# A change to a kernel

A Trainium2 kernel in Tile for eight cores. Each change is traced through the code before it is run; then its result is given, and at the end why.

## The inputs

From the reference program:

~~~python
kernel_name = 'mk_adaln_d1_jaxref_r4_f7cf9a'
~~~

The reference program's inputs, by name, type and shape, before any split over the cores:

~~~text
L0_attn_x: bfloat16 [4, 1024, 512]
L0_attn_ln1_g: bfloat16 [512]
L0_attn_ln1_b: bfloat16 [512]
L0_attn_ln2_g: bfloat16 [512]
L0_attn_ln2_b: bfloat16 [512]
L0_attn_tm_w: bfloat16 [512]
L0_attn_tm_u: bfloat16 [512]
L0_attn_tm_mu_r: bfloat16 [512]
L0_attn_tm_mu_k: bfloat16 [512]
L0_attn_tm_mu_v: bfloat16 [512]
L0_attn_tm_Wr: bfloat16 [512, 512]
L0_attn_tm_Wk: bfloat16 [512, 512]
L0_attn_tm_Wv: bfloat16 [512, 512]
L0_attn_tm_Wout: bfloat16 [512, 512]
L0_attn_cm_mu_r: bfloat16 [512]
L0_attn_cm_mu_k: bfloat16 [512]
L0_attn_cm_Wr: bfloat16 [512, 512]
L0_attn_cm_Wk: bfloat16 [512, 512]
L0_attn_cm_Wv: bfloat16 [512, 512]
L0_ffn_Wr: bfloat16 [8, 512]
L0_ffn_Wg: bfloat16 [8, 352, 512]
L0_ffn_Wu: bfloat16 [8, 352, 512]
L0_ffn_Wd: bfloat16 [8, 512, 352]
L0_ffn_Wsg: bfloat16 [704, 512]
L0_ffn_Wsu: bfloat16 [704, 512]
L0_ffn_Wsd: bfloat16 [512, 704]
L0_c: bfloat16 [4, 512]
L0_wmod: bfloat16 [512, 3072]
~~~

## The kernel

This version passes the check below. Parts that the changes do not touch are left out, as marked.

~~~python
import concourse.bass as bass
import concourse.tile as tile
from concourse import mybir
from concourse.libnrt import PhysicalAddress
from concourse.replica_groups import get_dma_mask_from_physical, logical_to_physical_core_id
BF = mybir.dt.bfloat16
F16 = mybir.dt.float16
F32 = mybir.dt.float32
I32 = mybir.dt.int32
U16 = mybir.dt.uint16
ALU = mybir.AluOpType
ACTF = mybir.ActivationFunctionType
AXX = mybir.AxisListType.X
ET = mybir.EngineType
AX = ("core_a", "core_b", "hbm")
AB = ("core_a", "core_b")
EPS = 1e-5
GROUPS = [list(range(8))]
R = 126
FT = [(0, 128), (128, 128), (256, 96)]
TW = ("tm_Wr", "tm_Wk", "tm_Wv", "tm_Wout", "cm_Wr", "cm_Wk", "cm_Wv")
def input_shard_spec():
    s = {"L0_attn_x": (AB, None, None), "L0_c": (AB, None)}
    for w in TW:
        s["L0_attn_" + w] = (AB, "hbm")
    for w in ("Wg", "Wu", "Wd"):
        s["L0_ffn_" + w] = (AX, None, None)
    s["L0_ffn_Wsg"] = ("hbm", AB)
    s["L0_ffn_Wsu"] = ("hbm", AB)
    s["L0_ffn_Wsd"] = (AB, "hbm")
    return s
def kernel(tc, ins, outs):
    nc = tc.nc
    out = outs[0]
# ... lines 35 to 41 stand in the diff
        pool = lambda n, b=1: es.enter_context(tc.sbuf_pool(name=n, bufs=b))
        cp, wp, ap_, kp = pool("const"), pool("wts"), pool("act"), pool("work", 2)
        ps = es.enter_context(tc.psum_pool(name="ps", bufs=3))
        pt_cm = tc.psum_pool(name="pt", bufs=1)
        pt = pt_cm.__enter__()
        ep_cm = tc.sbuf_pool(name="early", bufs=1)
        ep = ep_cm.__enter__()
# ... lines 49 to 68 stand in the diff
        for i, v in enumerate(vecA):
            SP.dma_start(out=vrowA[i:i + 1, :], in_=A(v)[:].unsqueeze(0))
        SP.dma_start(out=vrowA[6:8, :], in_=xin[0, bass.ds((pid % 2) * 510, 2), :])
        for i in range(3, 7):
            SP.dma_start(out=nat1[:, i, :], in_=A(TW[i])[:, :])
        vrowB = ep.tile([12, 512], BF, name="vrowB")
        for i, v in enumerate(vecB):
            SP.dma_start(out=vrowB[i:i + 1, :], in_=A(v)[:].unsqueeze(0))
        SP.dma_start(out=vrowB[4:12, :], in_=Fw("Wr")[:, :])
        ns = ap_.tile([128, 2052], BF, tag="xa", name="ns")
        natg = ns[:, 0:768].rearrange("p (i f n) -> p i f n", i=2, f=3)
        natsd = ns[:, 768:1120]
        for i, w in enumerate(("Wsg", "Wsu")):
            SP.dma_start(out=natg[:, i, 0:2, :], in_=Fw(w)[0:256, :].rearrange("(a p) n -> p a n", p=128))
            SP.dma_start(out=natg[0:96, i, 2, :], in_=Fw(w)[256:352, :])
        SP.dma_start(out=natsd, in_=Fw("Wsd")[:, :])
        natm = ep.tile([128, 2, 3, 512], BF, name="natm")
        natd = ap_.tile([128, 2052], BF, tag="h2T", name="natd")[:, 0:1408].rearrange("p (a n) -> p a n", a=4)
        for i, w in enumerate(("Wg", "Wu")):
            SP.dma_start(out=natm[:, i, 0:2, :], in_=Fw(w)[0, 0:256, :].rearrange("(a p) n -> p a n", p=128))
            SP.dma_start(out=natm[0:96, i, 2, :], in_=Fw(w)[0, 256:352, :])
        SP.dma_start(out=natd, in_=Fw("Wd")[0, :, :].rearrange("(a p) n -> p a n", p=128))
        ident = cp.tile([128, 128], BF, name="ident")
        G.memset(ident[:], 0.0)
        G.affine_select(out=ident[:], in_=ident[:], compare_op=ALU.not_equal, fill=1.0, base=0,
                        pattern=[[-1, 128]], channel_multiplier=1)
        mhalf = cp.tile([128, 8], F32, name="mhalf")
        G.memset(mhalf[:], -0.5)
        onesm = cp.tile([128, 128], F32, name="onesm")
        G.memset(onesm[:], 1.0 / 512)
        mtab = cp.tile([128, 8], F32, name="mtab")
        G.memset(mtab[:], 0.0)
        G.memset(mtab[:, 1:8:2], 1.0)
        maskc = cp.tile([128, 1], F32, name="maskc")
# ... lines 103 to 108 stand in the diff
                        pattern=[[1, 128]], channel_multiplier=-1)
        io = lambda t, pat, **kw: G.iota(t, pat, allow_small_or_imprecise_dtypes=True, **kw)
# ... lines 111 to 117 stand in the diff
        io(it64[:], [[1, 64]], base=0, channel_multiplier=0)
        val4 = cp.tile([128, 2], F32, name="val4")
        io(val4[:], [[512, 2]], base=0, channel_multiplier=4)
        pidx = cp.tile([128, 1], I32, name="pidx")
        io(pidx[:], [[0, 1]], base=0, channel_multiplier=1)
        plo = cp.tile([128, 2], I32, name="plo")
        V.tensor_scalar(plo[:, 0:1], pidx[:], 15, None, ALU.bitwise_and)
        V.tensor_scalar(plo[:, 1:2], pidx[:], 4, None, ALU.arith_shift_right)
        plof = cp.tile([128, 2], F32, name="plof")
        V.tensor_copy(plof[:], plo[:])
        Qm = cp.tile([128, 128], F16, name="Qm")
        V.tensor_scalar(Qm[:], it16[:].rearrange("p a b -> p (a b)"), plof[:, 0:1], None, ALU.is_equal)
        R8 = cp.tile([128, 8], F32, name="R8")
        V.tensor_scalar(R8[:], iota8[:], plof[:, 1:2], None, ALU.is_equal)
        src1 = ep.tile([128, 3, 256], BF, name="src1")
        src2 = ep.tile([128, 4, 256], BF, name="src2")
        src3 = ep.tile([128, 1088], BF, name="src3")
        src4 = ep.tile([128, 4352], BF, name="src4")
        dst1 = wp.tile([128, 8, 768], BF, name="dst1")
        dst2 = wp.tile([128, 8, 1024], BF, name="dst2")
        dst3 = wp.tile([128, 8, 1088], BF, name="dst3")
        dst4 = wp.tile([128, 8, 4352], BF, name="dst4")
# ... lines 140 to 145 left out
        def src_2():
            p = tp()
            for i in range(4):
                for j in range(2):
                    PE.transpose(p[:, (i * 2 + j) * 128:(i * 2 + j + 1) * 128], nat1[:, 3 + i, j * 128:(j + 1) * 128], ident[:])
            S.copy(src2[:].rearrange("p a b -> p (a b)"), p[:])
        def src_3():
            p = tp()
            for i in range(2):
                for f, (f0, fn) in enumerate(FT):
                    PE.transpose(p[:, i * 352 + f0:i * 352 + f0 + fn], natg[0:fn, i, f, :], ident[0:fn, 0:fn])
            S.copy(src3[:, 0:704], p[:, 0:704])
            p = tp()
            for f, (f0, fn) in enumerate(FT):
                PE.transpose(p[0:fn, f * 128:(f + 1) * 128], natsd[:, f0:f0 + fn], ident[:])
            S.copy(src3[:, 704:960], p[:, 0:256])
            S.copy(src3[0:96, 960:1088], p[0:96, 256:384])
        def src_4():
            for i in range(2):
                for k2_ in range(2):
                    p = tp()
                    for kk in range(2):
                        k = k2_ * 2 + kk
                        for f, (f0, fn) in enumerate(FT):
                            PE.transpose(p[:, kk * 352 + f0:kk * 352 + f0 + fn], natm[0:fn, i, f, k * 128:(k + 1) * 128], ident[0:fn, 0:fn])
                    S.copy(src4[:, i * 1408 + k2_ * 704:i * 1408 + (k2_ + 1) * 704], p[:, 0:704])
            for f, (f0, fn) in enumerate(FT):
                p = tp()
                for dt in range(4):
                    PE.transpose(p[0:fn, dt * 128:(dt + 1) * 128], natd[:, dt, f0:f0 + fn], ident[:])
# ... lines 176 to 181 stand in the diff
        vcB = cp.tile([128, 4, 4], F32, name="vcB")
        wrT = cp.tile([128, 4, 8], BF, name="wrT")
        pv = tp()
# ... lines 185 to 200 stand in the diff
                return vcA[:, k, i:i + 1]
# ... lines 202 to 218 stand in the diff
        def lhs2(w, ct, dt):
            o = w * 256 + (ct % 2) * 128
            return dst2[:, dt * 2 + ct // 2, o:o + 128]
        def row2(w, ct):
# ... lines 223 to 228 stand in the diff
        V.tensor_mul(sc[:], sg[:], ccol[:])
        scb = cp.tile([128, 4, 128], BF, name="scb")
        V.tensor_copy(scb[:], sc[:].unsqueeze(2).to_broadcast([128, 4, 128]))
        def mod_row(src):
            p = mm()
            for k in range(4):
                PE.matmul(p[:], scb[:, k, :], src[:, k, :], start=(k == 0), stop=(k == 3))
            return p
        def mod_cols(dst, src):
            p = mm()
            for j in range(4):
                for k in range(4):
                    PE.matmul(p[:, j:j + 1], src[:, k, j * 128:(j + 1) * 128], sc[:, k:k + 1], start=(k == 0), stop=(k == 3))
# ... lines 242 to 262 stand in the diff
            V.tensor_mul(e[:, :, n:2 * n], e[:, :, 0:n], e[:, :, 0:n])
            p = mm()
            for k in range(4):
                PE.matmul(p[:, 0:2 * n], onesm[:], e[:, k, 0:2 * n], start=(k == 0), stop=(k == 3))
            m = kp.tile([128, 4], F32, tag="hm_", name="hm_")
            V.tensor_copy(m[:, 0:2 * n], p[:, 0:2 * n])
            q = kp.tile([128, 2], F32, tag="hq", name="hq")
            V.tensor_mul(q[:, 0:n], m[:, 0:n], m[:, 0:n])
            V.tensor_sub(q[:, 0:n], m[:, n:2 * n], q[:, 0:n])
            G.tensor_scalar(q[:, 0:n], q[:, 0:n], EPS, None, ALU.add)
            G.tensor_tensor(q[:, 0:n], q[:, 0:n], mhalf[:, 0:n], ALU.pow)
            z = kp.tile([128, 4, 2], F32, tag="hz", name="hz")
            V.tensor_sub(z[:, :, 0:n], src, m[:, 0:n].unsqueeze(1).to_broadcast([128, 4, n]))
            V.tensor_mul(dst, z[:, :, 0:n], q[:, 0:n].unsqueeze(1).to_broadcast([128, 4, n]))
        def transposed(pz, z, u):
            for k in range(4):
                PE.transpose(pz[:, k * 256 + u * 128:k * 256 + (u + 1) * 128], z[:, k * 128:(k + 1) * 128], ident[:])
        h_sb = ap_.tile([128, 4, 512], BF, tag="h_sb", name="h_sb")
        hT = ap_.tile([128, 4, 514], BF, tag="hT", name="hT")
        xrk = big(0)[:].rearrange("p (a k n) -> p a k n", a=2, k=4)
        xvr = big(1)[:].rearrange("p (a k n) -> p a k n", a=2, k=4)
        xr, xk, xv, rw = xrk[:, 0], xrk[:, 1], xvr[:, 0], xvr[:, 1]
# ... lines 285 to 301 stand in the diff
        def halo1():
            zt = cp.tile([128, 4, 2], F32, name="zt")
            halo_norm(zt[:], vcA[:, :, 6:8], 2)
            V.tensor_mul(zt[:], zt[:], mcol[:, 4:8].unsqueeze(2).to_broadcast([128, 4, 2]))
            V.tensor_add(hraw[:], zt[:], mcol[:, 0:4].unsqueeze(2).to_broadcast([128, 4, 2]))
            halo_norm(zt[:], hraw[:], 2)
            V.tensor_mul(zt[:], zt[:], vcA[:, :, 0:1].to_broadcast([128, 4, 2]))
            V.tensor_add(zt[:], zt[:], vcA[:, :, 1:2].to_broadcast([128, 4, 2]))
            V.tensor_scalar(hT[:, :, 0:2], zt[:], maskc[:], None, ALU.mult)
        def mixes(dsts, srcT, mus, lo, n, soff):
            dl = kp.tile([128, 4, 258], BF, tag="dl", name="dl")
            for k in range(4):
                cur, prv = srcT[:, k, lo + soff:lo + soff + n], srcT[:, k, lo + soff - 1:lo + soff - 1 + n]
                V.tensor_sub(dl[:, k, 0:n], cur, prv)
                for d, mu in zip(dsts, mus):
                    V.scalar_tensor_tensor(d[:, k, lo:lo + n], dl[:, k, 0:n], vc(mu, k), prv, ALU.mult, ALU.add)
        def s1b(g):
            lo, n = (0, 257) if g == 0 else (257, 256)
            mixes((xr, xk, xv), hT, ("tm_mu_r", "tm_mu_k", "tm_mu_v"), lo, n, 1)
            for dt in range(4):
                pr, pk, pv_ = mm(), mm(), ma()
                for w, (p, src) in enumerate(((pr, xr), (pk, xk), (pv_, xv))):
# ... lines 324 to 326 left out
                S.activation(rs_[:, 0:n], pr[:, 0:n], ACTF.Sigmoid)
                ks_ = kp.tile([128, 257], BF, tag="sk", name="sk")
                S.activation(ks_[:, 0:n], pk[:, 0:n], ACTF.Sigmoid, bias=ub[:, dt:dt + 1])
                vs_ = kp.tile([128, 257], BF, tag="sv", name="sv")
                V.tensor_mul(vs_[:, 0:n], pv_[:, 0:n], ks_[:, 0:n])
                V.tensor_mul(rw[:, dt, lo:lo + n], vs_[:, 0:n], rs_[:, 0:n])
            if g == 0:
                p = mm()
                for dt in range(4):
                    for ct in range(4):
                        PE.matmul(p[:, dt:dt + 1], lhs2(0, ct, dt), rw[:, ct, 0:1], start=(ct == 0), stop=(ct == 3))
                xah = cp.tile([128, 4, 1], F32, name="xah")
                V.tensor_add(xah[:, :, 0], hraw[:, :, 1], p[:, 0:4])
                zh = cp.tile([128, 4, 1], F32, name="zh")
                halo_norm(zh[:], xah[:], 1)
                V.tensor_mul(zh[:], zh[:], vcB[:, :, 0:1])
                V.tensor_add(zh[:], zh[:], vcB[:, :, 1:2])
                V.tensor_scalar(h2T[:, :, 0:1], zh[:], maskc[:], None, ALU.mult)
            pz = tp()
            for u in range(2):
                tt = g * 2 + u
                p = ma()
# ... lines 349 to 369 stand in the diff
                t = lp.tile([128, 4, 512], BF, tag="wmx", name="wmx")
# ... lines 371 to 377 stand in the diff
                    mod_cols(mcol[:, 4 + 4 * i:8 + 4 * i], t)
            gbc = cp.tile([128, 4], BF, name="gbc")
            mod_cols(gbc[:], wms[3])
            clampg(mcol[:, 16:20], gbc[:], [128, 4])
            V.tensor_scalar(mcol[:, 12:16], mcol[:, 12:16], 1.0, None, ALU.add)
        k2 = ap_.tile([128, 4, 514], BF, tag="hT", name="k2")
        def s2(g):
            lo = g * 256
            mixes((xr, xk), h2T, ("cm_mu_r", "cm_mu_k"), lo, 256, 1)
            for dt in range(4):
                p = mm()
                for ct in range(4):
                    PE.matmul(p[:, 0:256], lhs2(2, ct, dt), xk[:, ct, lo:lo + 256], start=(ct == 0), stop=(ct == 3))
                rk = kp.tile([128, 256], BF, tag="rk", name="rk")
                S.activation(rk[:], p[:, 0:256], ACTF.Relu)
                V.tensor_mul(k2[:, dt, lo:lo + 256], rk[:], rk[:])
            pz = tp()
            for u in range(2):
                tt = g * 2 + u
                tk = slice(tt * 128, (tt + 1) * 128)
                p = ma()
                for ct in range(4):
                    PE.matmul(r4(p), xr[:, ct, tk], row2(1, ct), start=(ct == 0), stop=(ct == 3))
                r2 = kp.tile([128, 512], BF, tag="r2", name="r2")
                S.activation(r2[:], p[:], ACTF.Sigmoid)
# ... lines 403 to 418 stand in the diff
        def router(g):
            hm = hms[g]
            t_ = lambda shape, dt_, name: ap_.tile(shape, dt_, name=f"{name}{g}")
            p = mm()
            for u in range(2):
                for k in range(4):
                    PE.matmul(p[:, u * 8:u * 8 + 8], hm[:, u * 128:(u + 1) * 128, k], wrT[:, k, :], start=(k == 0), stop=(k == 3))
            lg = t_([128, 2, 8], F32, "lg")
# ... lines 427 to 434 left out
            M = t_([128, 2, 2, 8], BF, "M")
            for c in range(2):
                V.tensor_tensor(M[:, c], iota8[:].unsqueeze(1).to_broadcast([128, 2, 8]),
                                ixf[:, :, c:c + 1].to_broadcast([128, 2, 8]), ALU.is_equal)
            Ms = t_([128, 2, 8], BF, "Ms")
            V.tensor_add(Ms[:], M[:, 0], M[:, 1])
# ... lines 441 to 448 left out
            cnt = t_([128, 9], F32, "cnt")
            V.tensor_scalar(cnt[:, 0:8], posn[:, 16:24], 1.0, float(R), ALU.max, ALU.min)
            V.reduce_max(cnt[:, 8:9], posn[:, 16:24], axis=AXX)
            cnti = t_([128, 9], I32, "cnti")
            V.tensor_copy(cnti[:], cnt[:])
            ov = t_([128, 16], F32, "ov")
            V.tensor_scalar(ov[:], posn[:, 0:16], R - 0.5, 4096.0, ALU.is_ge, ALU.mult)
            V.tensor_add(ov[:], ov[:], posn[:, 0:16])
            pb = t_([128, 2, 8], F32, "pb")
            V.tensor_add(pb[:], ov[:].rearrange("p (u e) -> p u e", u=2), base128[:].unsqueeze(1).to_broadcast([128, 2, 8]))
            sm_ = t_([128, 2, 2, 8], F32, "smk")
            for c in range(2):
                V.tensor_mul(sm_[:, c], M[:, c], pb[:])
            sl = t_([128, 4], F32, "sl")
            V.reduce_sum(sl[:], sm_[:].rearrange("p c u e -> p (c u) e"), axis=AXX)
            si = t_([128, 3, 4], I32, "si")
            V.tensor_copy(si[:, 0], sl[:])
# ... lines 466 to 468 left out
            V.tensor_copy(sf[:], si[:, 1:3])
            p = mm()
            for c in range(2):
                for u in range(2):
                    j = c * 2 + u
                    a = kp.tile([128, 128], BF, tag="dA", name="dA", bufs=4)
                    V.tensor_scalar(a[:], it16[:].rearrange("p a b -> p (a b)"), sf[:, 0, j:j + 1], None, ALU.is_equal)
                    b = kp.tile([128, 64], BF, tag="dB", name="dB", bufs=4)
# ... lines 477 to 483 stand in the diff
            idx = t_([128, 96], U16, "idx")
            V.tensor_copy(idx[:], p[:, 0:96])
            d = t_([128, 2, 8], F32, "dd")
            V.tensor_sub(d[:], m8[:], m8[:, :, 0:1].to_broadcast([128, 2, 8]))
            e1 = t_([128, 2, 8], F32, "e1")
            e2 = t_([128, 2, 8], F32, "e2")
            S.activation(e1[:], d[:], ACTF.Sigmoid)
            S.activation(e2[:], d[:], ACTF.Sigmoid, scale=-1.0)
            V.reciprocal(e2[:], e2[:])
            V.tensor_mul(e1[:], e1[:], e2[:])
            sm2 = t_([128, 2], F32, "sm2")
            V.reduce_sum(sm2[:], e1[:], axis=AXX)
# ... lines 496 to 507 stand in the diff
                V.tensor_mul(wg[:], r["M"][:, 1], r["w"][:, :, 1:2].to_broadcast([128, 2, 8]))
                V.tensor_add(wf[:], wf[:], wg[:])
                acc = fp.tile([128, 2, 512], F32, tag="wmx", name="acc")
                V.memset(acc[:], 0.0)
                for e in range(8):
                    gu = fp.tile([128, 3, 256], BF, tag="fgu", name="fgu")
                    for f, (f0, fn) in enumerate(FT):
                        pg, pu = mm(), mm()
                        for k in range(4):
                            PE.matmul(pg[0:fn, 0:256], dst4[:, e, k * 352 + f0:k * 352 + f0 + fn], hm[:, :, k], start=(k == 0), stop=(k == 3))
                        for k in range(4):
                            PE.matmul(pu[0:fn, 0:256], dst4[:, e, 1408 + k * 352 + f0:1408 + k * 352 + f0 + fn], hm[:, :, k], start=(k == 0), stop=(k == 3))
                        sl = fp.tile([128, 256], BF, tag="fsl", name="fsl")
                        S.activation(sl[0:fn, :], pg[0:fn, 0:256], ACTF.Silu)
                        V.tensor_mul(gu[0:fn, f, :], sl[0:fn, :], pu[0:fn, 0:256])
                    for u in range(2):
                        p = mm()
                        for f, (f0, fn) in enumerate(FT):
                            PE.matmul(p[:], gu[0:fn, f, u * 128:(u + 1) * 128], dst4[0:fn, e, 2816 + f * 512:2816 + (f + 1) * 512], start=(f == 0), stop=(f == 2))
# ... lines 527 to 533 stand in the diff
            gu = late.tile([128, 2, 3, 256], BF, tag="sgu", name=f"sgu{g}")
            for hh in range(2):
                for f, (f0, fn) in enumerate(FT):
                    pp = mm()
                    for j in range(2):
                        for k in range(4):
                            PE.matmul(pp[0:fn, j * 256:(j + 1) * 256], dst3[:, k * 2 + hh, j * 352 + f0:j * 352 + f0 + fn], hm[:, :, k], start=(k == 0), stop=(k == 3))
                    sl = late.tile([128, 256], BF, tag="sl", name="sl", bufs=2)
                    S.activation(sl[0:fn, :], pp[0:fn, 0:256], ACTF.Silu)
                    V.tensor_mul(gu[0:fn, hh, f, :], sl[0:fn, :], pp[0:fn, 256:512])
            for u in range(2):
                tt = g * 2 + u
                p = mm()
                for hh in range(2):
                    for f, (f0, fn) in enumerate(FT):
                        PE.matmul(r4(p), gu[0:fn, hh, f, u * 128:(u + 1) * 128], dst3[0:fn, hh:8:2, 704 + f * 128:704 + (f + 1) * 128],
                                  start=(hh == 0 and f == 0), stop=(hh == 1 and f == 2))
                t = kp.tile([128, 512], BF, tag="t2", name="t2")
                V.tensor_mul(t[:], p[:], gb[:])
# ... lines 553 to 564 stand in the diff
                PE.move_shape([r0, r1], [[(4, n)], [(1, n)]])
                pg, pu, py = banks[2 * (e % 2)], banks[2 * (e % 2) + 1], banks[4]
                for j, p in enumerate((pg, pu)):
                    for f, (f0, fn) in enumerate(FT):
# ... lines 569 to 575 stand in the diff
                V.tensor_mul(gu[:].rearrange("p f n -> p (f n)"), sl[:], pu[:, 0:3 * R])
                for dt in range(4):
                    for f, (f0, fn) in enumerate(FT):
                        PE.matmul(py[:, dt * R:(dt + 1) * R].shape_from_register(r1),
# ... lines 580 to 619 stand in the diff
        r1 = router(1)
        outA = ap_.tile([128, 2052], BF, tag="xa", name="outA")
        outT = [outA[:, t * 512:(t + 1) * 512] for t in range(4)]
        pt_cm.__exit__(None, None, None)
# ... lines 624 to 637 stand in the diff
                    if rank == 0:
                        if g == 0:
                            cc.wait_entry_barrier(synchronizes=[land[:, :, :, :]])
                        due = sum(get_dma_mask_from_physical(logical_to_physical_core_id(arm.logical + i, arm.node_id_4), dst).bit_count()
# ... lines 642 to 660 stand in the diff
~~~

## The check

Each version is built for the chip and then run in the instruction-level simulator with its race detector on. The run must end, and the outputs must be finite and agree with the reference within bounds. A version can fail by a data race, a semaphore race, a deadlock, NaN or inf, wrong values, a read of memory that it has not written, or a refusal by the build. The simulator fills memory that was never written with NaN and refuses most reads of bytes that still belong to an earlier tile. Tile gives a tile its slot at its first write; tiles of one tag take their slots in the order in which the code first writes them, while other ready work may be reordered; a deadlock over slots is found when the kernel is built.

## Change 1, to the kernel above

~~~diff
--- before.py
+++ after.py
@@ -35,7 +35,6 @@
     A = lambda n: ins["L0_attn_" + n]
     Fw = lambda n: ins["L0_ffn_" + n]
     V, S, G, PE, SP = nc.vector, nc.scalar, nc.gpsimd, nc.tensor, nc.sync
-    pid = nc.sync.partition_id()
     import contextlib
     es = contextlib.ExitStack()
     with es:
@@ -49,20 +48,22 @@
         mm = lambda: ps.tile([128, 512], F32, tag="mm", name="mm")
         ma = lambda: pt.tile([128, 512], F32, tag="ma", name="ma", bufs=2)
         tp = lambda: pt.tile([128, 1024], BF, tag="tp", name="tp", bufs=3)
+        big = lambda i: ap_.tile([128, 4112], BF, tag=f"big{i}", name=f"big{i}")
+        crow = ep.tile([1, 512], BF, name="crow")
+        S.dma_start(out=crow[:], in_=ins["L0_c"][:, :])
+        wm = big(1)[:, 0:4096].rearrange("p (k n) -> p k n", k=4)
+        wmod = ins["L0_wmod"][:, :].rearrange("(k p) n -> p k n", p=128)
+        S.dma_start(out=wm[:, :, 512:1024], in_=wmod[:, :, 512:1024])
+        S.dma_start(out=wm[:, :, 0:512], in_=wmod[:, :, 0:512])
+        nat1 = ep.tile([128, 7, 256], BF, name="nat1")
+        for i in range(3):
+            SP.dma_start(out=nat1[:, i, :], in_=A(TW[i])[:, :])
+        pid = nc.sync.partition_id()
         x_sb = ap_.tile([128, 4, 512], BF, name="x_sb")
         xin = A("x")
         for g in range(2):
             SP.dma_start(out=x_sb[:, 2 * g:2 * g + 2, :],
                          in_=xin[0, bass.ds((pid % 2) * 512 + g * 256, 256), :].rearrange("(t p) d -> p t d", p=128))
-        crow = ep.tile([1, 512], BF, name="crow")
-        S.dma_start(out=crow[:], in_=ins["L0_c"][:, :])
-        big = lambda i: ap_.tile([128, 4112], BF, tag=f"big{i}", name=f"big{i}")
-        wm = big(1)[:, 0:4096].rearrange("p (k n) -> p k n", k=4)
-        wmod = ins["L0_wmod"][:, :].rearrange("(k p) n -> p k n", p=128)
-        S.dma_start(out=wm, in_=wmod[:, :, 0:1024])
-        nat1 = ep.tile([128, 7, 256], BF, name="nat1")
-        for i in range(3):
-            SP.dma_start(out=nat1[:, i, :], in_=A(TW[i])[:, :])
         vecA = ("ln1_g", "ln1_b", "tm_mu_r", "tm_mu_k", "tm_mu_v", "tm_u")
         vecB = ("ln2_g", "ln2_b", "cm_mu_r", "cm_mu_k")
         vrowA = ep.tile([8, 512], BF, name="vrowA")
@@ -103,6 +104,8 @@
         SP.dma_start(out=maskc[:], in_=mtab[:, bass.ds(pid, 1)])
         onesb = cp.tile([128, 128], BF, name="onesb")
         G.memset(onesb[:], 1.0)
+        zerob = cp.tile([128, 128], BF, name="zerob")
+        G.memset(zerob[:], 0.0)
         tri = cp.tile([128, 128], BF, name="tri")
         G.memset(tri[:], 1.0)
         G.affine_select(out=tri[:], in_=tri[:], compare_op=ALU.is_gt, fill=0.0, base=0,
@@ -111,7 +114,7 @@
         iota8 = cp.tile([128, 8], F32, name="iota8")
         io(iota8[:], [[1, 8]], base=0, channel_multiplier=0)
         base128 = cp.tile([128, 8], F32, name="base128")
-        io(base128[:], [[128, 8]], base=0, channel_multiplier=0)
+        io(base128[:].rearrange("p (a b) -> p a b", a=4), [[256, 4], [R, 2]], base=0, channel_multiplier=0)
         it16 = cp.tile([128, 8, 16], BF, name="it16")
         io(it16[:], [[0, 8], [1, 16]], base=0, channel_multiplier=0)
         it64 = cp.tile([128, 64], BF, name="it64")
@@ -176,6 +179,8 @@
                 S.copy(src4[0:fn, 2816 + f * 512:2816 + (f + 1) * 512], p[0:fn, 0:512])
         G.memset(src3[96:128, 960:1088], 0.0)
         G.memset(src4[96:128, 2816 + 1024:4352], 0.0)
+        warm = cp.tile([128, 1], F32, name="warm")
+        S.activation(warm[:], mhalf[:, 0:1], ACTF.Sigmoid)
         src_1()
         ccol = cp.tile([128, 4], F32, name="ccol")
         vcA = cp.tile([128, 4, 8], F32, name="vcA")
@@ -185,16 +190,18 @@
         for k in range(4):
             PE.transpose(pv[:, 2 * k:2 * k + 1], crow[:, k * 128:(k + 1) * 128], ident[0:1, 0:1])
         V.tensor_copy(ccol[:], pv[:, 0:8:2])
-        pv = tp()
-        for k in range(4):
-            PE.transpose(pv[:, k * 8:k * 8 + 8], vrowA[:, k * 128:(k + 1) * 128], ident[0:8, 0:8])
-        V.tensor_copy(vcA[:], pv[:, 0:32].rearrange("p (k v) -> p k v", k=4))
-        src_2()
-        pv = tp()
-        for k in range(4):
-            PE.transpose(pv[:, k * 12:k * 12 + 12], vrowB[:, k * 128:(k + 1) * 128], ident[0:12, 0:12])
-        V.tensor_copy(vcB[:], pv[:, 0:48].rearrange("p (k v) -> p k v", k=4)[:, :, 0:4])
-        V.tensor_copy(wrT[:], pv[:, 0:48].rearrange("p (k v) -> p k v", k=4)[:, :, 4:12])
+        def vecs_a():
+            pv = tp()
+            for k in range(4):
+                PE.transpose(pv[:, k * 8:k * 8 + 8], vrowA[:, k * 128:(k + 1) * 128], ident[0:8, 0:8])
+            V.tensor_copy(vcA[:], pv[:, 0:32].rearrange("p (k v) -> p k v", k=4))
+            V.tensor_scalar(ub[:], vcA[:, :, 5], 18.420680743952367, None, ALU.add)
+        def vecs_b():
+            pv = tp()
+            for k in range(4):
+                PE.transpose(pv[:, k * 12:k * 12 + 12], vrowB[:, k * 128:(k + 1) * 128], ident[0:12, 0:12])
+            V.tensor_copy(vcB[:], pv[:, 0:48].rearrange("p (k v) -> p k v", k=4)[:, :, 0:4])
+            V.tensor_copy(wrT[:], pv[:, 0:48].rearrange("p (k v) -> p k v", k=4)[:, :, 4:12])
         def vc(name, k):
             if name in vecA:
                 i = vecA.index(name)
@@ -202,17 +209,6 @@
             i = vecB.index(name)
             return vcB[:, k, i:i + 1]
         ub = cp.tile([128, 4], F32, name="ub")
-        V.tensor_scalar(ub[:], vcA[:, :, 5], 18.420680743952367, None, ALU.add)
-        src_3()
-        src_4()
-        with tc.collective(replica_groups=GROUPS, shared_outs=[dst1[:], dst2[:], dst3[:], dst4[:]], sems=8) as cc:
-            linc = G.remote_dma_broadcast_local_sem_inc
-            for i, (d, s_) in enumerate(((dst1, src1), (dst2, src2), (dst3, src3), (dst4, src4))):
-                sap = s_[:].rearrange("p a b -> p (a b)") if len(s_.shape) == 3 else s_[:]
-                inc = cc.remote_dma_broadcast_einops(d[:], sap, remote_sem=cc.sems[i], repeat="R p f -> S p R f",
-                                                     local_sem=cc.sems[4 + i])
-                cc.wait_inc(cc.sems[4 + i], linc, acquire_for_writing=[s_[:]])
-                cc.wait_inc(cc.sems[i], inc, acquire=[d[:]])
         def lhs1(w, ct, dt):
             o = w * 256 + (ct % 2) * 128
             return dst1[:, dt * 2 + ct // 2, o:o + 128]
@@ -223,6 +219,15 @@
             o = w * 256 + (ct % 2) * 128
             return dst2[:, ct // 2:8:2, o:o + 128]
         r4 = lambda p: p[:].rearrange("p (a b) -> p a b", a=4)
+        cc_cm = tc.collective(replica_groups=GROUPS, shared_outs=[dst1[:], dst2[:], dst3[:], dst4[:]], sems=8)
+        cc1 = cc_cm.__enter__()
+        def gather(i, d, s_):
+            sap = s_[:].rearrange("p a b -> p (a b)") if len(s_.shape) == 3 else s_[:]
+            inc = cc1.remote_dma_broadcast_einops(d[:], sap, remote_sem=cc1.sems[i], repeat="R p f -> S p R f",
+                                                  local_sem=cc1.sems[4 + i])
+            cc1.wait_inc(cc1.sems[4 + i], G.remote_dma_broadcast_local_sem_inc, acquire_for_writing=[s_[:]])
+            cc1.wait_inc(cc1.sems[i], inc, acquire=[d[:]])
+        gather(0, dst1, src1)
         sg = cp.tile([128, 4], F32, name="sg")
         S.activation(sg[:], ccol[:], ACTF.Sigmoid)
         sc = cp.tile([128, 4], BF, name="sc")
@@ -242,21 +247,25 @@
             V.tensor_copy(dst, p[:, 0:4])
         s_bc = ep.tile([128, 512], BF, name="s_bc")
         a_bc = ep.tile([128, 512], BF, name="a_bc")
+        S.activation(a_bc[:], mod_row(wm[:, :, 512:1024])[:], ACTF.Identity, bias=1.0)
         S.copy(s_bc[:], mod_row(wm[:, :, 0:512])[:])
-        S.activation(a_bc[:], mod_row(wm[:, :, 512:1024])[:], ACTF.Identity, bias=1.0)
         mcol = cp.tile([128, 20], F32, name="mcol")
         mod_cols(mcol[:, 0:4], wm[:, :, 0:512])
         mod_cols(mcol[:, 4:8], wm[:, :, 512:1024])
         V.tensor_scalar(mcol[:, 4:8], mcol[:, 4:8], 1.0, None, ALU.add)
-        def norm(dst, src):
-            st = kp.tile([128, 6], F32, tag="st", bufs=6, name="st")
-            V.bn_stats(st[:], src)
-            mv = kp.tile([128, 2], F32, tag="mv", bufs=6, name="mv")
-            V.bn_aggr(mv[:], st[:])
-            rs = kp.tile([128, 1], F32, tag="rs", bufs=6, name="rs")
-            G.tensor_scalar(rs[:], mv[:, 1:2], EPS, None, ALU.add)
-            G.tensor_tensor(rs[:], rs[:], mhalf[:, 0:1], ALU.pow)
-            V.tensor_scalar(dst, src, mv[:, 0:1], rs[:], ALU.subtract, ALU.mult)
+        def norm2(dsts, srcs):
+            mv = kp.tile([128, 2, 2], F32, tag="mv", bufs=4, name="mv")
+            for u in range(2):
+                st = kp.tile([128, 6], F32, tag="st", bufs=6, name="st")
+                V.bn_stats(st[:], srcs[u])
+                V.bn_aggr(mv[:, u, :], st[:])
+            rs = kp.tile([128, 2], F32, tag="rs", bufs=4, name="rs")
+            G.tensor_scalar(rs[:], mv[:, :, 1], EPS, None, ALU.add)
+            G.tensor_tensor(rs[:], rs[:], mhalf[:, 0:2], ALU.pow)
+            nm = kp.tile([128, 1], F32, tag="nm", bufs=4, name="nm")
+            V.scalar_tensor_tensor(nm[:], mv[:, 1, 0:1], -1.0, rs[:, 1:2], ALU.mult, ALU.mult)
+            S.activation(dsts[1], srcs[1], ACTF.Identity, bias=nm[:], scale=rs[:, 1:2])
+            V.tensor_scalar(dsts[0], srcs[0], mv[:, 0, 0:1], rs[:, 0:1], ALU.subtract, ALU.mult)
         def halo_norm(dst, src, n):
             e = kp.tile([128, 4, 4], F32, tag="he", name="he")
             V.tensor_copy(e[:, :, 0:n], src)
@@ -285,17 +294,17 @@
         xa = ap_.tile([128, 2052], BF, tag="xa", name="xa")[:, 0:2048].rearrange("p (t d) -> p t d", t=4)
         h2T = ap_.tile([128, 2052], BF, tag="h2T", name="h2T")[:].rearrange("p (k n) -> p k n", k=4)
         hraw = cp.tile([128, 4, 2], F32, name="hraw")
+        zt2 = lambda: kp.tile([128, 2, 512], BF, tag="z", name="z", bufs=2)
         def s1a(g):
             pz = tp()
-            for u in range(2):
-                tt = g * 2 + u
-                z = kp.tile([128, 512], BF, tag="z", name="z")
-                norm(z[:], x_sb[:, tt, :])
-                V.tensor_mul(z[:], z[:], a_bc[:])
-                V.tensor_add(h_sb[:, tt, :], z[:], s_bc[:])
-                z1 = kp.tile([128, 512], BF, tag="z1", name="z1")
-                norm(z1[:], h_sb[:, tt, :])
-                transposed(pz, z1, u)
+            z = zt2()
+            norm2([z[:, u, :] for u in range(2)], [x_sb[:, g * 2 + u, :] for u in range(2)])
+            V.tensor_mul(z[:], z[:], a_bc[:].unsqueeze(1).to_broadcast([128, 2, 512]))
+            V.tensor_add(h_sb[:, 2 * g:2 * g + 2, :], z[:], s_bc[:].unsqueeze(1).to_broadcast([128, 2, 512]))
+            z1 = zt2()
+            norm2([z1[:, u, :] for u in range(2)], [h_sb[:, g * 2 + u, :] for u in range(2)])
+            for u in range(2):
+                transposed(pz, z1[:, u], u)
             for k in range(4):
                 S.activation(hT[:, k, 2 + g * 256:258 + g * 256], pz[:, k * 256:(k + 1) * 256],
                              ACTF.Identity, bias=vc("ln1_b", k), scale=vc("ln1_g", k))
@@ -349,21 +358,23 @@
                 for ct in range(4):
                     PE.matmul(r4(p), rw[:, ct, 1 + tt * 128:129 + tt * 128], row2(0, ct), start=(ct == 0), stop=(ct == 3))
                 V.tensor_add(xa[:, tt, :], p[:], h_sb[:, tt, :])
-                z1 = kp.tile([128, 512], BF, tag="z1", name="z1")
-                norm(z1[:], xa[:, tt, :])
-                transposed(pz, z1, u)
+            z1 = zt2()
+            norm2([z1[:, u, :] for u in range(2)], [xa[:, g * 2 + u, :] for u in range(2)])
+            for u in range(2):
+                transposed(pz, z1[:, u], u)
             for k in range(4):
                 S.activation(h2T[:, k, 1 + g * 256:257 + g * 256], pz[:, k * 256:(k + 1) * 256],
                              ACTF.Identity, bias=vc("ln2_b", k), scale=vc("ln2_g", k))
         ga = cp.tile([128, 512], BF, name="ga")
         gb = cp.tile([128, 512], BF, name="gb")
         def clampg(dst, src, shape):
-            t1 = kp.tile(shape, BF, tag="z", name="cg1")
-            t2 = kp.tile(shape, BF, tag="z1", name="cg2")
-            V.scalar_tensor_tensor(t1[:], src, -1.0, src, ALU.mult, ALU.max)
-            V.tensor_scalar(t1[:], t1[:], 0.25, None, ALU.max)
-            V.tensor_scalar(t2[:], src, 0.0, 2.0, ALU.is_ge, ALU.mult)
-            V.scalar_tensor_tensor(dst, t2[:], -1.0, t1[:], ALU.add, ALU.mult)
+            t1 = kp.tile(shape, BF, tag="r2", name="cg1")
+            t2 = kp.tile(shape, BF, tag="t2", name="cg2")
+            G.tensor_scalar(t2[:], src, 0.0, 2.0, ALU.is_ge, ALU.mult)
+            G.tensor_scalar(t2[:], t2[:], -1.0, None, ALU.add)
+            G.tensor_tensor(t1[:], src, t2[:], ALU.mult)
+            G.tensor_scalar(t1[:], t1[:], 0.25, None, ALU.max)
+            G.tensor_tensor(dst, t1[:], t2[:], ALU.mult)
         def late_mod(lp):
             wms = []
             for i in range(4):
@@ -371,7 +382,7 @@
                 SP.dma_start(out=t[:], in_=wmod[:, :, 1024 + i * 512:1536 + i * 512])
                 wms.append(t)
                 if i in (0, 3):
-                    raw = kp.tile([128, 512], BF, tag="base", name="raw")
+                    raw = kp.tile([128, 512], BF, tag="raw", name="raw", bufs=1)
                     S.copy(raw[:], mod_row(t)[:])
                     clampg((ga, gb)[i // 3][:], raw[:], [128, 512])
                 else:
@@ -403,16 +414,15 @@
                 p = mm()
                 for ct in range(4):
                     PE.matmul(r4(p), k2[:, ct, tk], row2(3, ct), start=(ct == 0), stop=(ct == 3))
-                base = kp.tile([128, 512], BF, tag="base", name="base")
-                V.tensor_mul(base[:], xa[:, tt, :], ga[:])
-                V.tensor_add(base[:], base[:], x_sb[:, tt, :])
-                V.tensor_mul(r2[:], r2[:], ga[:])
                 t = kp.tile([128, 512], BF, tag="t2", name="t2")
                 V.tensor_mul(t[:], p[:], r2[:])
-                V.tensor_add(x1[:, tt, :], t[:], base[:])
-                z1 = kp.tile([128, 512], BF, tag="z1", name="z1")
-                norm(z1[:], x1[:, tt, :])
-                transposed(pz, z1, u)
+                V.tensor_add(t[:], t[:], xa[:, tt, :])
+                V.tensor_mul(t[:], t[:], ga[:])
+                V.tensor_add(x1[:, tt, :], t[:], x_sb[:, tt, :])
+            z1 = zt2()
+            norm2([z1[:, u, :] for u in range(2)], [x1[:, g * 2 + u, :] for u in range(2)])
+            for u in range(2):
+                transposed(pz, z1[:, u], u)
             for k in range(4):
                 S.activation(hms[g][:, :, k], pz[:, k * 256:(k + 1) * 256],
                              ACTF.Identity, bias=mcol[:, 8 + k:9 + k], scale=mcol[:, 12 + k:13 + k])
@@ -477,7 +487,7 @@
                     V.tensor_scalar(b[:], it64[:], sf[:, 1, j:j + 1], val4[:, u:u + 1], ALU.is_equal, ALU.mult)
                     PE.matmul(p[:, 0:64], a[:], b[:], start=(j == 0), stop=(j == 3))
             s4 = t_([128, 4], F32, "s4")
-            V.tensor_scalar(s4[:], sl[:], 1023.0, 4.0, ALU.min, ALU.mult)
+            V.tensor_scalar(s4[:], sl[:], 1023.0, 2.0, ALU.min, ALU.mult)
             rb = t_([128, 4, 8], F16, "rb")
             V.tensor_mul(rb[:], s4[:].unsqueeze(2).to_broadcast([128, 4, 8]), R8[:].unsqueeze(1).to_broadcast([128, 4, 8]))
             PE.matmul(p[:, 64:96], Qm[:], rb[:].rearrange("p a b -> p (a b)"), start=True, stop=True)
@@ -496,12 +506,19 @@
             V.reciprocal(sm2[:], sm2[:])
             w = t_([128, 2, 2], F32, "w")
             V.tensor_mul(w[:], e1[:, :, 0:2], sm2[:].unsqueeze(2).to_broadcast([128, 2, 2]))
-            return dict(M=M, w=w, cnti=cnti, idx=idx)
-        def overflow(g, r, fp):
-            flag = nc.values_load(r["cnti"][0:1, 8:9], engines=[ET.PE, ET.Activation, ET.DVE], min_val=0, max_val=256,
+            return dict(M=M, w=w, cnt=cnt, cnti=cnti, idx=idx)
+        def overflow(rr, fp):
+            most = cp.tile([128, 1], F32, name="most")
+            V.tensor_max(most[:], rr[0]["cnt"][:, 8:9], rr[1]["cnt"][:, 8:9])
+            mosti = cp.tile([128, 1], I32, name="mosti")
+            V.tensor_copy(mosti[:], most[:])
+            flag = nc.values_load(mosti[0:1, 0:1], engines=[ET.PE, ET.Activation, ET.DVE], min_val=0, max_val=256,
                                   skip_runtime_bounds_check_because="a count of the 256 tokens of a half")
-            hm = hms[g]
             with tc.If(flag > R):
+                for g in range(2):
+                    dense(g, rr[g], fp, (bases, x1)[g])
+        def dense(g, r, fp, base):
+                hm = hms[g]
                 wf = fp.tile([128, 2, 8], F32, tag="wf", name="wf")
                 wg = fp.tile([128, 2, 8], F32, tag="wg", name="wg")
                 V.tensor_mul(wf[:], r["M"][:, 0], r["w"][:, :, 0:1].to_broadcast([128, 2, 8]))
@@ -527,7 +544,7 @@
                         V.scalar_tensor_tensor(acc[:, u, :], p[:], wf[:, u, e:e + 1], acc[:, u, :], ALU.mult, ALU.add)
                 for u in range(2):
                     V.tensor_mul(acc[:, u, :], acc[:, u, :], gb[:])
-                    V.tensor_add(x1[:, g * 2 + u, :], x1[:, g * 2 + u, :], acc[:, u, :])
+                    V.tensor_add(base[:, g * 2 + u, :], base[:, g * 2 + u, :], acc[:, u, :])
                 V.memset(r["w"][:], 0.0)
         def shared(g):
             hm = hms[g]
@@ -553,12 +570,15 @@
                 V.tensor_add(bases[:, tt, :], t[:], x1[:, tt, :])
         def sparse(g, r, banks):
             hm = hms[g]
-            y = big(g)[:, 0:4096].rearrange("p (e n k) -> p e n k", e=8, k=4)
-            hmf = hm[:]
-            G.memset(y[:, :, R:128, :], 0.0)
+            yt = big(g)
+            y = yt[:, 0:4096].rearrange("p (j a n i) -> p j i a n", j=2, a=4, i=2)
+            G.memset(yt[:, 0:4096].rearrange("p (a n i) -> p a n i", a=8, i=2)[:, :, 2 * R:256, :], 0.0)
             for e in range(8):
-                hg = late.tile([128, 128, 4], BF, tag="hg", name="hg", bufs=3)
-                G.indirect_copy(hg[:, 0:R, :], hmf, r["idx"][:, e * 8:(e + 1) * 8], i_know_this_is_slow=True)
+                if e % 2 == 0:
+                    hgp = late.tile([128, 2 * R, 4], BF, tag="hg", name="hg", bufs=2)
+                    G.indirect_copy(hgp[:], hm[:], r["idx"][:, e * 8:e * 8 + 16], i_know_this_is_slow=True)
+                hg = hgp[:, (e % 2) * R:(e % 2) * R + R, :]
+                ye = y[:, :, :, e // 2, (e % 2) * R:(e % 2) * R + R]
                 n = nc.values_load(r["cnti"][0:1, e:e + 1], engines=[ET.PE], min_val=1, max_val=R,
                                    skip_runtime_bounds_check_because="clamped to 1..R by max and min")
                 r0, r1 = PE.shape_register(g * 16 + 2 * e), PE.shape_register(g * 16 + 2 * e + 1)
@@ -569,7 +589,7 @@
                         for k in range(4):
                             PE.matmul(p[:, f * R:(f + 1) * R].shape_from_register(r1),
                                       dst4[:, e, j * 1408 + k * 352 + f0:j * 1408 + k * 352 + f0 + 128],
-                                      hg[:, 0:R, k].shape_from_register(r0), start=(k == 0), stop=(k == 3))
+                                      hg[:, :, k].shape_from_register(r0), start=(k == 0), stop=(k == 3))
                 sl = late.tile([128, 3 * R], BF, tag="esl", name="esl", bufs=2)
                 S.activation(sl[:], pg[:, 0:3 * R], ACTF.Silu)
                 gu = late.tile([128, 3, R], BF, tag="egu", name="egu", bufs=2)
@@ -580,40 +600,53 @@
                                   dst4[:, e, 2816 + f * 512 + dt * 128:2816 + f * 512 + (dt + 1) * 128],
                                   gu[:, f, :].shape_from_register(r1), start=(f == 0), stop=(f == 2))
                 if e % 2 == 0:
-                    V.tensor_mul(y[:, e, 0:R, :].rearrange("p n k -> p k n"), py[:, 0:4 * R].rearrange("p (k n) -> p k n", k=4),
-                                 mcol[:, 16:20].unsqueeze(2).to_broadcast([128, 4, R]))
+                    V.tensor_mul(ye, py[:, 0:4 * R].rearrange("p (j i n) -> p j i n", j=2, i=2),
+                                 mcol[:, 16:20].rearrange("p (j i) -> p j i", j=2).unsqueeze(3).to_broadcast([128, 2, 2, R]))
                 else:
                     for dt in range(4):
-                        S.activation(y[:, e, 0:R, dt], py[:, dt * R:(dt + 1) * R], ACTF.Identity, scale=mcol[:, 16 + dt:17 + dt])
-            return y
-        def combine(g, r, y):
-            yf = y.rearrange("p e n k -> p (e n) k")
+                        S.activation(ye[:, dt // 2, dt % 2, :], py[:, dt * R:(dt + 1) * R], ACTF.Identity, scale=mcol[:, 16 + dt:17 + dt])
+            return yt
+        def picks(g, r, yt):
+            ys = []
+            for j in range(2):
+                t = late.tile([128, 512, 2], BF, tag=f"ysel{j}", name="ysel")
+                G.indirect_copy(t[:], yt[:, j * 2048:(j + 1) * 2048].rearrange("p (n i) -> p n i", i=2), r["idx"][:, 64:96], i_know_this_is_slow=True)
+                ys.append(t)
+            return ys
+        def combine(g, r, ys):
             for u in range(2):
                 tt = g * 2 + u
                 pp = []
                 for c in range(2):
-                    ys = late.tile([128, 128, 4], BF, tag="ysel", name="ysel", bufs=3)
-                    o = 64 + (c * 2 + u) * 8
-                    G.indirect_copy(ys[:], yf, r["idx"][:, o:o + 8], i_know_this_is_slow=True)
                     p = mm()
+                    o = (c * 2 + u) * 128
                     for k in range(4):
-                        PE.matmul(p[:, k * 128:(k + 1) * 128], ys[:, :, k], ident[:], start=True, stop=True)
+                        PE.matmul(p[:, k * 128:(k + 1) * 128], ys[k // 2][:, o:o + 128, k % 2], ident[:], start=True, stop=True)
                     pp.append(p)
                 t = kp.tile([128, 512], F32, tag="dl", name="cmb")
                 V.scalar_tensor_tensor(t[:], pp[0][:], r["w"][:, u, 0:1], bases[:, tt, :], ALU.mult, ALU.add)
                 V.scalar_tensor_tensor(outT[tt], pp[1][:], r["w"][:, u, 1:2], t[:], ALU.mult, ALU.add)
         s1a(0)
+        vecs_a()
         halo1()
+        src_2()
+        gather(1, dst2, src2)
         s1a(1)
+        vecs_b()
+        src_3()
+        gather(2, dst3, src3)
         s1b(0)
+        src_4()
+        gather(3, dst4, src4)
+        cc_cm.__exit__(None, None, None)
         s1b(1)
         ep_cm.__exit__(None, None, None)
         late = es.enter_context(tc.sbuf_pool(name="late", bufs=1))
         late_mod(late)
         x1 = late.tile([128, 4, 512], BF, name="x1")
         hms = [late.tile([128, 256, 4], BF, name=f"hm{g}") for g in range(2)]
+        land = nc.dram_tensor("land", [8, 4, 128, 512], BF)
         bases = ap_.tile([128, 4, 512], BF, tag="h_sb", name="bases")
-        land = nc.dram_tensor("land", [8, 4, 128, 512], BF)
         s2(0)
         r0 = router(0)
         s2(1)
@@ -624,14 +657,15 @@
         pb = es.enter_context(tc.psum_pool(name="pb", bufs=1))
         banks = [pb.tile([128, 512], F32, name=f"bank{i}") for i in range(5)]
         for b in banks:
-            V.memset(b[:], 0.0)
-        overflow(0, r0, late)
-        overflow(1, r1, late)
+            PE.matmul(b[:], zerob[:], x_sb[:, 0, :], start=True, stop=True)
+        of = out[:, :, :].rearrange("b t d -> (b t) d").rearrange("(r t p) d -> r t p d", r=8, t=4)
+        y0 = sparse(0, r0, banks)
         shared(0)
-        of = out[:, :, :].rearrange("b t d -> (b t) d").rearrange("(r t p) d -> r t p d", r=8, t=4)
+        p0 = picks(0, r0, y0)
+        overflow((r0, r1), late)
         with tc.collective(replica_groups=GROUPS, shared_outs=[land[:, :, :, :]], sems=4) as cc:
             def send(g):
-                for arm in tc.SwitchCoreId([ET.Pool]):
+                for arm in tc.SwitchCoreId([ET.Pool, ET.SP]):
                     rank = arm.logical % 8
                     dst = logical_to_physical_core_id(arm.logical - rank, arm.node_id_4)
                     pa = PhysicalAddress.from_phys(dst, node_id=arm.node_id_4)
@@ -642,19 +676,17 @@
                                   for i in range(1, 8))
                         for tt in (2 * g, 2 * g + 1):
                             cc.wait_inc(cc.sems[tt], due, acquire=[land[:, tt, :, :]])
+                            SP.dma_start(out=of[0, tt], in_=outT[tt])
+                            SP.dma_start(out=of[1:8, tt], in_=land[1:8, tt, :, :])
                     else:
                         mask = get_dma_mask_from_physical(arm.pa.phys, dst)
                         for tt in (2 * g, 2 * g + 1):
                             cc.remote_dma(land[rank, tt, :, :], outT[tt], remote_sem=cc.sems[tt],
                                           pid=pa.pnc, routing_id=pa.rid, dma_engine_mask=mask)
-                with tc.If(pid == 0):
-                    for tt in (2 * g, 2 * g + 1):
-                        SP.dma_start(out=of[0, tt], in_=outT[tt])
-                        SP.dma_start(out=of[1:8, tt], in_=land[1:8, tt, :, :])
-            y0 = sparse(0, r0, banks)
-            combine(0, r0, y0)
+            combine(0, r0, p0)
+            y1 = sparse(1, r1, banks)
             send(0)
-            y1 = sparse(1, r1, banks)
+            p1 = picks(1, r1, y1)
             shared(1)
-            combine(1, r1, y1)
+            combine(1, r1, p1)
             send(1)
~~~

### Trace

1. The diff in order.
 - Setup: `pid` moves below the first loads; `crow`, `wm` (now two DMAs on the Activation queue) and `nat1` load before `x_sb`.
 - Constants: `zerob` is added; `base128` becomes `[[256, 4], [R, 2]]`; a `warm` activation is added.
 - Vectors: the inline fills of `vcA`, `ub`, `vcB` and `wrT` move into `vecs_a()` and `vecs_b()`; inline `src_2/3/4` go.
 - Collective: it opens through `cc_cm`, with `gather(i, ...)` on `sems[i]` and `sems[4+i]`.
 - Norm: `norm` becomes `norm2`, with tags `mv`, `rs`, `nm`, `st`; `z` and `z1` share tag `z` with 2 bufs.
 - `clampg` goes to GpSimd with tags `r2`, `t2`; `raw` gets its own tag.
 - `s2` applies `ga` differently; `s4` uses factor 2; the router returns `cnt`.
 - `overflow` takes both halves and calls `dense` with `bases` or `x1`.
 - `sparse` gathers pairs (`hgp`) and has a new `y` layout; `picks` is new.
 - The call sequence, the bank initialisation, `send` and the stores change.

2. Moved loads. `x_sb` is still indexed with `pid`, and `pid = nc.sync.partition_id()` stands directly above it. `vrowA[6:8]` and `maskc` use `pid` further down. The two halves of `wm` cover columns 0 to 511 and 512 to 1023, so all 4096 elements are written before `mod_row` and `mod_cols`. Closed.

3. Slot numbers. `base128[e]` = 256*(e//2) + 126*(e%2): e=0 gives 0, e=1 gives 126, e=5 gives 638, e=7 gives 894. The largest kept slot is 894+125 = 1019. Do two experts overlap? e=0 ends at 125, e=1 spans 126 to 251, and e=2 starts at 256. They do not overlap. An overflowed token has 4096 added; `s4` clamps it to 1023, which is pair 3, n=255, inside the memset range `2 * R:256`. Closed.

4. Gather indices. A pair owns 256 slots, 16 columns of 16, and `idx[:, e*8:e*8+16]` for e=0, 2, 4, 6 gives columns 0, 16, 32, 48. The copy takes 252 entries of 256. The factors `sf` come from partly omitted lines, but the low and high parts of a slot match `it16` (16 values) and `it64` (64 values) as printed. `s4` reaches 1023*2 = 2046, exact in fp16, and the row of `picks` has 2048 elements, so 2046 and 2047 fit. Closed.

5. `y` layout. `(j a n i)` is 2*4*256*2 = 4096. `ye` for e=3 is a=1, n from 126 to 251, shape [128, 2, 2, 126], with element steps j 2048, i 1, n 2. In `tensor_mul` the output has three free dims, and the Trainium skill on VectorE operands names `s3s3d3_tt` as three 3-D patterns. Only one input, `py`, lies in PSUM; `mcol` is in SBUF. The odd branch writes `ye[:, dt // 2, dt % 2, :]`, 126 elements. `combine` reads `ys[k // 2][..., k % 2]`, so k=3 is j=1, i=1, matching dt=3. Closed.

6. Banks. `PE.matmul(b[:], zerob[:], x_sb[:, 0, :], start=True, stop=True)` writes 128x512 zeros per bank; x is finite and `zerob` is memset. Each later register-shaped matmul starts with `start=(k == 0)`. Columns past n hold zeros or older finite results. Closed.

7. `norm2`. `mv[:, u, :]` is written for u=0 and 1 before `rs`; `nm` = -mean1*rs1, so the ScalarE path gives x*rs - mean*rs, the same normalisation. GpSimd reads `mv`, `rs` and `mhalf`, all in SBUF. Tag `z` with 2 bufs: in one `s1a`, `z` takes one slot and `z1` the other; `z` has its last read before `z1` is read. The next `z` waits for release of the first, which depends on nothing later. Closed.

8. `clampg`. With s = 2*(src>=0)-1, `t1` = src*s = |src|, the maximum with 0.25, then times s. Same values as before. All operands are in SBUF; `raw` is copied out of PSUM by ScalarE first. Closed.

9. Moved fills, traced name by name through the call sequence. The new order is `s1a(0)`, `vecs_a()`, `halo1()`, `src_2()`, `gather(1, ...)`, `s1a(1)`, `vecs_b()`, and so on. What does `s1a(0)` read? Its end is `S.activation(hT[:, k, 2 + g * 256:258 + g * 256], pz[...], ACTF.Identity, bias=vc("ln1_b", k), scale=vc("ln1_g", k))`. `vecA` holds `"ln1_g"` at 0 and `"ln1_b"` at 1, so `vc` returns `vcA[:, k, 0:1]` and `vcA[:, k, 1:2]`.

10. Who has written `vcA` by then? The tile is declared as `vcA = cp.tile([128, 4, 8], F32, name="vcA")`, which writes nothing. The former inline `V.tensor_copy(vcA[:], ...)`, ahead of every stage, is removed. The only printed writer is now inside `vecs_a()`, and the definition of that function emits nothing. Its sole call follows `s1a(0)`.
 Could reordering rescue it? Dependencies follow the order in which the code issues accesses: the activation comes first, so the later copy is a write after a read and is held behind it. At k=0, g=0 the activation has no producer for its bias and scale. The same holds for k=1, 2, 3. This does not depend on schedule.

11. The other moved fills. `halo1` reads `vcA` after `vecs_a`. `ub` is written in `vecs_a` and first read in `s1b(0)`. `vcB` is written in `vecs_b` before `s1b(0)`; `wrT` before the routers. `src_2` precedes `gather(1)`, `src_3` `gather(2)`, `src_4` `gather(3)`, and `src_1()` stands before `gather(0)`. Only `vcA` in `s1a(0)` is early.

12. Overflow order. `dense(0)` adds to `bases` after `shared(0)` has formed it; `dense(1)` adds to `x1` before `shared(1)` reads it. `w` is zeroed before both combines. `most` takes the larger `cnt[:, 8:9]`. Closed.

13. Sends. The SP stores now stand in the rank 0 arm after `cc.wait_inc(cc.sems[tt], due, acquire=[land[:, tt, :, :]])`; the switch includes `ET.SP`. `of[0, tt]` comes from `outT[tt]`, written by `combine`. How the acquire maps onto SP is the builder's affair; no fault shows in the lines.

14. Weighing. Slots, layout, gathers and the overflow path close. One fault is certain on every schedule and comes early: `s1a(0)` uses `vcA` as bias and scale before its only writer is issued. What the machine would see is bytes of a tile that have never been written. That is forecast as a read of unwritten memory. If such a read were let through, the NaN fill would reach `hT`; a refusal at build over the missing slot is a further, less likely form.

Verdict before the run: it reads memory that it has not written, or goes out of bounds (chance of passing: 3 in 100).

### Result

The version read memory that it had not written, or went out of bounds.

~~~text
concourse.bass_interp.WorkerFailure: Worker process crashed during simulation: 3 (exit code 1), 5 (exit code 1), 6 (exit code 1)
Worker 3 raised RuntimeError: Attempt to read data for sbuf tensor vcA_223 (id: 43) accessed memory that's uninitialized
(The other workers' errors are in this exception's `raised`, and on stderr.)
~~~

## Trying a fix

Step 10 of the trace found this fault: worker 3's unwritten `vcA_223` is the `vcA` that `s1a(0)` reads as bias and scale before `vecs_a()`. Calling `vecs_a()` first supplies the writer; `ub` follows along, and `vecs_b()` already precedes `s1b(0)` and the routers.

~~~diff
--- before.py
+++ after.py
@@ -627,6 +627,6 @@
                 V.scalar_tensor_tensor(t[:], pp[0][:], r["w"][:, u, 0:1], bases[:, tt, :], ALU.mult, ALU.add)
                 V.scalar_tensor_tensor(outT[tt], pp[1][:], r["w"][:, u, 1:2], t[:], ALU.mult, ALU.add)
+        vecs_a()
         s1a(0)
-        vecs_a()
         halo1()
         src_2()
~~~

The copy into `vcA` is now issued before the first activation that reads it, so that activation waits for it. The new order takes one `tp` slot of 3 earlier and frees it after one copy into `vcA`, so no slot cycle arises. What remains is a later fault that the crash hid, perhaps in the rank 0 stores, the pair gathers or the new `y` layout; a pass is more likely. Chance of passing: 80 in 100.

The patched version passed the check.

The run confirms that the fill before `s1a(0)` closes the unwritten read and that no fault behind it fails the check; the patched version was not run on a chip. The patch cures the fault by supplying the missing producer, and gives up only the issue of this fill behind `s1a(0)`. By the same order, a call of `vecs_a()` right after the declaration of `ub` should also do; that was not run. No slot cycle appeared.

## Why change 1 failed

Tile takes dependencies from the order in which the code issues accesses. A read issued before any write therefore has no producer, and a copy issued after it cannot be brought ahead of it. The rule comes from that issue order and the check's refusal of unwritten memory. In the earlier kernel the inline copy ahead of every stage protected the activation.

On a chip (not run) the activation would take whatever those SBUF bytes held as scale and bias, so `hT` would be wrong there too.

The trace in hindsight. Steps 9 and 10 decided it. One sentence in step 6 is false: "Each later register-shaped matmul starts with `start=(k == 0)`". That holds for the matmuls into `pg` and `pu`; those into `py` have `start=(f == 0)`. Every group still begins with a start, so the conclusion on the banks stands. Step 4 rested partly on omitted lines for `sf`, and step 13 left the acquire on SP to the builder. The passing run of the patched version raises no objection to either in the simulator; it settles nothing about a chip.

To carry over. When inline fills become functions called among the stages, follow each filled tile to its first reader in the new call sequence, including readers hidden behind a helper such as `vc`, and check that the filling call is issued before it.
